# Gated attention weights: both top-2 weights from one tanh, folded into the probability matrix, with the DVE ordering rearranged to match

A Trainium2 kernel in raw Bass, reviewed for correctness before it was run.

## The reference

~~~python
import numpy as np
import jax
import jax.numpy as jnp
def _softmax(x, axis=-1):
    return jax.nn.softmax(x, axis=axis)
def _gelu(x):
    return jax.nn.gelu(x, approximate=True)
def _silu(x):
    return jax.nn.silu(x)
def _sigmoid(x):
    return jax.nn.sigmoid(x)
def _layernorm(x, axis=-1, eps=1e-05):
    m = jnp.mean(x, axis=axis, keepdims=True)
    v = jnp.var(x, axis=axis, keepdims=True)
    return (x - m) / jnp.sqrt(v + eps)
def _scatter_add(tgt, idx, src, axis=0):
    return tgt.at[idx].add(src)
def _segment_sum(src, seg, n):
    return jax.ops.segment_sum(src, seg, n)
kernel_name = 'mk_flamingo_gated_d1_seqx_r8_09de60'
def setup_inputs(seed: int=0):
    np.random.seed(seed)
    _w = jnp.asarray
    def _rec_inputs():
        import jax
        import jax.numpy as jnp
        _rk = jax.random.key(seed)
        x = -0.000125 + 0.9999 * jax.random.normal(jax.random.fold_in(_rk, 1), (8, 256, 256), jnp.float32)
        _lenS = 256 - jax.random.randint(jax.random.fold_in(_rk, 7), (8,), 0, max(1, 256 // 4) + 1, jnp.int32)
        _lenS2 = 64 - jax.random.randint(jax.random.fold_in(_rk, 8), (8,), 0, max(1, 64 // 4) + 1, jnp.int32)
        _ctx_2048P = jax.random.normal(jax.random.fold_in(_rk, 11), (8, 16, 256), jnp.float32)
        _ctx_2048c = jax.random.dirichlet(jax.random.fold_in(_rk, 511), 0.3 * jnp.ones((16,), jnp.float32), (8, 64))
        _ctx_2048t = jnp.einsum('bsk,bkd->bsd', _ctx_2048c, _ctx_2048P)
        _ctx_2048t = _ctx_2048t * jax.lax.rsqrt(jnp.mean(jnp.square(_ctx_2048t)) + 1e-12) * 0.953939
        ctx_2048 = 0.00222621 + 0.99962 * (_ctx_2048t + 0.3 * jax.random.normal(jax.random.fold_in(_rk, 611), (8, 64, 256), jnp.float32))
        itok_Sx4_0_63 = jax.random.randint(jax.random.fold_in(_rk, 12), (256, 4), 0, 64, jnp.int32)
        _g = jax.random.normal(jax.random.fold_in(_rk, 9001), (2, 1), jnp.float32)
        _g = jnp.sign(_g) * jnp.maximum(jnp.abs(_g), 1.0) + (_g == 0) * 1.0
        g_xattn = _g[0]
        g_ffn = _g[1]
        return (x, ctx_2048, itok_Sx4_0_63, g_xattn, g_ffn)
    x, ctx_2048, itok_Sx4_0_63, g_xattn, g_ffn = _rec_inputs()
    def _L0_xattn_setup():
        import math
        import jax, jax.numpy as jnp
        import numpy as np
        B, S, D, N, K, TOPK = (4, 512, 256, 64, 4, 2)
        key = jax.random.key(seed)
        k0, k1, k2, k3, k4 = jax.random.split(key, 5)
        token_states = jax.random.normal(k0, (B, S, D), dtype=jnp.float32)
        set_states = jax.random.normal(k1, (B, N, D), dtype=jnp.float32)
        desc_router = jax.random.normal(k2, (N, D), dtype=jnp.float32)
        token_to_sets = jax.random.randint(k3, (S, K), 0, N)
        bound = 1.0 / math.sqrt(D)
        W_q = jax.random.uniform(k4, (D, D), jnp.float32, -bound, bound)
        b_q = jnp.zeros((D,), jnp.float32)
        return {'token_states': token_states, 'set_states': set_states, 'desc_router': desc_router, 'W_q': W_q, 'b_q': b_q, 'token_to_sets': token_to_sets}
    _L0_xattn_all = _L0_xattn_setup()
    _L0_xattn_in = {k: v for k, v in _L0_xattn_all.items() if k in ('desc_router', 'W_q', 'b_q')}
    del _L0_xattn_all
    def _L0_ffn_setup():
        import jax, jax.numpy as jnp
        import numpy as np
        BLOCK_SIZE = 32
        HIDDEN_SIZE = 256
        MLP_DIM = 2048
        NVFP4_LUT = jnp.array([0.0, 0.5, 1.0, 1.5, 2.0, 3.0, 4.0, 6.0, 0.0, -0.5, -1.0, -1.5, -2.0, -3.0, -4.0, -6.0], dtype=jnp.float32)
        def dequant_nvfp4(W_packed, scales, block=BLOCK_SIZE):
            N = W_packed.shape[0]
            low = W_packed & 15
            high = W_packed >> 4 & 15
            idx = jnp.stack([low, high], axis=-1).reshape(N, -1)
            vals = NVFP4_LUT[idx]
            K = vals.shape[1]
            vals = vals.reshape(N, K // block, block) * scales[:, :, None]
            return vals.reshape(N, K)
        key = jax.random.key(seed)
        ks = jax.random.split(key, 7)
        x = jax.random.normal(ks[0], (4, 32, HIDDEN_SIZE), dtype=jnp.float32)
        gate_W_packed = jax.random.randint(ks[1], (MLP_DIM, HIDDEN_SIZE // 2), 0, 32, dtype=jnp.int32)
        gate_scales = jax.random.uniform(ks[2], (MLP_DIM, HIDDEN_SIZE // BLOCK_SIZE), dtype=jnp.float32) * 0.1 + 0.001
        up_W_packed = jax.random.randint(ks[3], (MLP_DIM, HIDDEN_SIZE // 2), 0, 32, dtype=jnp.int32)
        up_scales = jax.random.uniform(ks[4], (MLP_DIM, HIDDEN_SIZE // BLOCK_SIZE), dtype=jnp.float32) * 0.1 + 0.001
        down_W_packed = jax.random.randint(ks[5], (HIDDEN_SIZE, MLP_DIM // 2), 0, 32, dtype=jnp.int32)
        down_scales = jax.random.uniform(ks[6], (HIDDEN_SIZE, MLP_DIM // BLOCK_SIZE), dtype=jnp.float32) * 0.1 + 0.001
        return {'x': x, 'gate_W_packed': gate_W_packed, 'gate_scales': gate_scales, 'up_W_packed': up_W_packed, 'up_scales': up_scales, 'down_W_packed': down_W_packed, 'down_scales': down_scales}
    _L0_ffn_all = _L0_ffn_setup()
    _L0_ffn_in = {k: v for k, v in _L0_ffn_all.items() if k in ('gate_W_packed', 'gate_scales', 'up_W_packed', 'up_scales', 'down_W_packed', 'down_scales')}
    del _L0_ffn_all
    return {'x': x, 'ctx_2048': ctx_2048, 'itok_Sx4_0_63': itok_Sx4_0_63, 'g_xattn': g_xattn, 'g_ffn': g_ffn, 'L0_xattn_desc_router': _L0_xattn_in['desc_router'], 'L0_xattn_W_q': _L0_xattn_in['W_q'], 'L0_xattn_b_q': _L0_xattn_in['b_q'], 'L0_ffn_gate_W_packed': _L0_ffn_in['gate_W_packed'], 'L0_ffn_gate_scales': _L0_ffn_in['gate_scales'], 'L0_ffn_up_W_packed': _L0_ffn_in['up_W_packed'], 'L0_ffn_up_scales': _L0_ffn_in['up_scales'], 'L0_ffn_down_W_packed': _L0_ffn_in['down_W_packed'], 'L0_ffn_down_scales': _L0_ffn_in['down_scales']}
def reference(x, ctx_2048, itok_Sx4_0_63, g_xattn, g_ffn, L0_xattn_desc_router, L0_xattn_W_q, L0_xattn_b_q, L0_ffn_gate_W_packed, L0_ffn_gate_scales, L0_ffn_up_W_packed, L0_ffn_up_scales, L0_ffn_down_W_packed, L0_ffn_down_scales):
    import jax
    import jax.numpy as jnp
    def _L0_xattn_ref(token_states, set_states, desc_router, W_q, b_q, token_to_sets):
        import math
        import jax, jax.numpy as jnp
        import numpy as np
        B, S, D, N, K, TOPK = (4, 512, 256, 64, 4, 2)
        batch, seq_len, d = token_states.shape
        num_sets = set_states.shape[1]
        scale = 1.0 / math.sqrt(d)
        q = jnp.einsum('bsd,ed->bse', token_states, W_q) + b_q
        scores = jnp.einsum('bse,ne->bsn', q, desc_router) * scale
        valid = token_to_sets >= 0
        mask = ((token_to_sets[:, :, None] == jnp.arange(num_sets)[None, None, :]) & valid[:, :, None]).any(axis=1)
        neg_inf = jnp.array(-jnp.inf, scores.dtype)
        scores = jnp.where(mask[None, :, :], scores, neg_inf)
        topk_vals, topk_idx = jax.lax.top_k(scores, TOPK)
        b_i = jnp.arange(batch)[:, None, None]
        s_i = jnp.arange(seq_len)[None, :, None]
        scores = jnp.full_like(scores, neg_inf).at[b_i, s_i, topk_idx].set(topk_vals)
        weights = jax.nn.softmax(scores, axis=-1)
        return jnp.einsum('bsn,bnd->bsd', weights, set_states)
    def _L0_ffn_ref(x, gate_W_packed, gate_scales, up_W_packed, up_scales, down_W_packed, down_scales):
        import jax, jax.numpy as jnp
        import numpy as np
        BLOCK_SIZE = 32
        HIDDEN_SIZE = 256
        MLP_DIM = 2048
        NVFP4_LUT = jnp.array([0.0, 0.5, 1.0, 1.5, 2.0, 3.0, 4.0, 6.0, 0.0, -0.5, -1.0, -1.5, -2.0, -3.0, -4.0, -6.0], dtype=jnp.float32)
        def dequant_nvfp4(W_packed, scales, block=BLOCK_SIZE):
            N = W_packed.shape[0]
            low = W_packed & 15
            high = W_packed >> 4 & 15
            idx = jnp.stack([low, high], axis=-1).reshape(N, -1)
            vals = NVFP4_LUT[idx]
            K = vals.shape[1]
            vals = vals.reshape(N, K // block, block) * scales[:, :, None]
            return vals.reshape(N, K)
        B, S, H = x.shape
        xt = x.reshape(B * S, H)
        Wg = dequant_nvfp4(gate_W_packed, gate_scales)
        Wu = dequant_nvfp4(up_W_packed, up_scales)
        Wd = dequant_nvfp4(down_W_packed, down_scales)
        gate = jnp.einsum('th,nh->tn', xt, Wg)
        up = jnp.einsum('th,nh->tn', xt, Wu)
        gelu = jnp.tanh(0.7978845608028654 * (gate + 0.044715 * gate ** 3)) * gate * 0.5 + gate * 0.5
        inter = gelu * up
        out = jnp.einsum('tn,hn->th', inter, Wd)
        return out.reshape(B, S, H)
    x = x + jnp.tanh(g_xattn[0]) * _L0_xattn_ref(_layernorm(x, axis=-1), ctx_2048, L0_xattn_desc_router, L0_xattn_W_q, L0_xattn_b_q, itok_Sx4_0_63)
    x = x + jnp.tanh(g_ffn[0]) * _L0_ffn_ref(_layernorm(x, axis=-1), L0_ffn_gate_W_packed, L0_ffn_gate_scales, L0_ffn_up_W_packed, L0_ffn_up_scales, L0_ffn_down_W_packed, L0_ffn_down_scales)
    return x
_drawn_inputs = setup_inputs
def setup_inputs(seed=0):
    import zlib
    import numpy as np
    out = dict(_drawn_inputs(seed))
    spreads = {'L0_xattn_b_q': (0.0, 0.1)}
    factors = {}
    for name, (base, spread) in spreads.items():
        noise = np.random.default_rng([zlib.crc32(name.encode()), seed]).standard_normal(out[name].shape)
        drawn = base * np.exp(spread * noise) if base else spread * noise
        out[name] = jnp.asarray(drawn.astype(out[name].dtype))
    for name, factor in factors.items():
        out[name] = (out[name] * factor).astype(out[name].dtype)
    return out
~~~

## The kernel before

This version passed the check below.

Parts that the change does not touch are left out, as marked.

~~~python
from contextlib import ExitStack
import concourse.bass as bass
from concourse import mybir
ALU = mybir.AluOpType
ACT = mybir.ActivationFunctionType
AXIS = mybir.AxisListType
F32 = mybir.dt.float32
F32R = mybir.dt.float32r
BF16 = mybir.dt.bfloat16
I32 = mybir.dt.int32
U32 = mybir.dt.uint32
U8 = mybir.dt.uint8
F8E5 = mybir.dt.float8e5
P = 128
LN_EPS = 1e-5
MASKED = -3.0e38
GELU_CUBIC = 0.044715
GELU_SCALE = 0.7978845608028654
LOW_NIBBLES = 0x0F0F0F0F
CODE_BITS = 0x8E8E8E8E - (1 << 32)
FP4_SHIFT = 16384.0
def build_program(
# ... lines 23 to 38 left out
):
    BATCH, SEQ, D = x.shape
    SETS = ctx_sets.shape[1]
    PICKS = token_sets.shape[1]
    MLP = gate_packed.shape[0]
    KT = D // P
    HALVES = SEQ // P
    CB = 2
    CHUNKS = BATCH // CB
    ST = SEQ
    TOK = CB * ST
    UNITS = MLP // P
    STEPS = CHUNKS * UNITS
    PAIRS = UNITS // 2
    GROUPS = PAIRS // 2
    BLK = 32
    SEGS = 6
    CODES = SEGS * P
    NB = 2 * P // BLK
    GU = 4 * P
    RING = 2
    GU_RING = 3
    LAG = 2
    SCORE_SCALE = float(D) ** -0.5
# ... lines 63 to 66 left out
    AT_OUT = (12, 15)
# ... lines 68 to 74 left out
    with ExitStack() as stack:
        def sb(name, shape, dt=F32):
            return stack.enter_context(nc.sbuf_tensor(name, shape, dt))
        def psum(name, shape):
            return stack.enter_context(nc.psum_tensor(name, shape, F32))
        def sem(name):
            return stack.enter_context(nc.semaphore(name))
        x_sb = sb("x_sb", [P, BATCH, HALVES * D])
        ctx_sb = sb("ctx_sb", [SETS, BATCH, D])
        tok_sb = sb("tok_sb", [P, HALVES, PICKS], I32)
        router_sb = sb("router_sb", [SETS, D])
        wq_mean = sb("wq_mean", [P, KT])
        wq_mean_neg = sb("wq_mean_neg", [P, KT])
        bq_sb = sb("bq_sb", [P, KT])
        router_t = sb("router_t", [P, KT, SETS])
        score_w = sb("score_w", [P, KT, SETS])
        iota_i = sb("iota_i", [P, SETS], I32)
        iota_f = sb("iota_f", [P, SETS])
        allowed = sb("allowed", [P, HALVES, SETS])
        score_bias = sb("score_bias", [P, HALVES, SETS])
        gates_in = sb("gates_in", [P, 2])
        gates = sb("gates", [P, 2])
        half_gate = sb("half_gate", [P, 1])
        ident = sb("ident", [P, P])
        minus_half = sb("minus_half", [P, HALVES])
        stats_1 = sb("stats_1", [P, CB, HALVES, 6])
        moments_1 = sb("moments_1", [P, CB, HALVES, 2])
        var_1 = sb("var_1", [P, CB, HALVES])
        rstd_1 = sb("rstd_1", [P, CB, HALVES])
        stats_2 = sb("stats_2", [P, CB, HALVES, 6])
        moments_2 = sb("moments_2", [P, CB, HALVES, 2])
        var_2 = sb("var_2", [P, CB, HALVES])
        rstd_2 = sb("rstd_2", [P, CB, HALVES])
        x_t = sb("x_t", [P, CB, KT, ST])
        normed = sb("normed", [P, CB, HALVES, D])
        scores = sb("scores", [P, CB, HALVES, SETS])
        top8 = sb("top8", [P, CB, HALVES, 8])
        top8_at = sb("top8_at", [P, CB, HALVES, 8], U32)
        top2_at = sb("top2_at", [P, CB, HALVES, 2])
        lead = sb("lead", [P, CB, HALVES])
        lead_tanh = sb("lead_tanh", [P, CB, HALVES])
        ratio = sb("ratio", [P, CB, HALVES])
        first_weight = sb("first_weight", [P, CB, HALVES])
        second = sb("second", [P, CB, HALVES, SETS])
        probs = sb("probs", [P, CB, HALVES, SETS])
        probs_t = sb("probs_t", [SETS, CB, ST])
        out_t = sb("out_t", [P, KT, TOK])
        packed = sb("packed", [P, 2, 2, CODES], I32)
        scales_sb = sb("scales_sb", [P, PAIRS, SEGS, NB])
        code_bytes = sb("code_bytes", [P, 2, CODES // 4], I32)
        nibbles = sb("nibbles", [P, 2, CODES // 4], I32)
        code_bits = sb("code_bits", [P, 2, 2 * CODES // 4], I32)
        w_nat = sb("w_nat", [P, 2, 2 * CODES])
        w_hi = sb("w_hi", [P, UNITS, CODES], F32R)
        w_lo = sb("w_lo", [P, UNITS, CODES], F32R)
        xt_hi = sb("xt_hi", [P, 2, KT, TOK], F32R)
        xt_lo = sb("xt_lo", [P, 2, KT, TOK], F32R)
        act = sb("act", [P, RING, TOK])
        half_gu = sb("half_gu", [P, RING, TOK])
        wq_sb = half_gu[:, 0, :].rearrange("p (k d) -> p k d", k=KT)
        bq_wide = half_gu[:, 1, 0:KT * P].rearrange("p (k e) -> p k e", k=KT)
        hits = act[:, 0, :].rearrange("p (k h n) -> p k h n", k=PICKS, h=HALVES)
        warm_src = act[:, 1, 0:P].bitcast(BF16)
        act_hi = sb("act_hi", [P, RING, TOK], F32R)
        act_lo = sb("act_lo", [P, RING, TOK], F32R)
        gu_ps = psum("gu_ps", [P, GU_RING, TOK])
        acc_ps = psum("acc_ps", [P, KT, TOK])
        att_ps = psum("att_ps", [P, CB, TOK])
        dec_ps = psum("dec_ps", [P, GU])
        x_loaded = [sem(f"x_loaded{b}") for b in range(CB)]
# ... lines 145 to 171 left out
        scaled = sem("scaled")
        tile_turned = sem("tile_turned")
        hi_stored = sem("hi_stored")
        lo_stored = sem("lo_stored")
        attn = sem("attn")
        var_1_ready = sem("var_1_ready")
        rstd_1_ready = sem("rstd_1_ready")
        x_turned = sem("x_turned")
        x_t_copied = sem("x_t_copied")
        scores_done = sem("scores_done")
        scores_read = sem("scores_read")
        lead_ready = sem("lead_ready")
        ratio_ready = sem("ratio_ready")
        lead_tanh_ready = sem("lead_tanh_ready")
        probs_ready = sem("probs_ready")
        probs_turned = sem("probs_turned")
        probs_copied = sem("probs_copied")
        attended = sem("attended")
        var_2_ready = sem("var_2_ready")
        rstd_2_ready = sem("rstd_2_ready")
        normed_ready = sem("normed_ready")
        ln2_turned = sem("ln2_turned")
        xt_hi_ready = sem("xt_hi_ready")
        xt_lo_ready = sem("xt_lo_ready")
        gate_done = sem("gate_done")
# ... lines 197 to 215 left out
        def tile_after_gate(n):
            return tile_of(n + 2) if n % 2 == 1 and n + 2 < UNITS else None
        def tile_after_up(n):
            return tile_of(n + 2) if n % 2 == 0 and n + 2 < UNITS else None
        def tile_after_down(n):
            return down_tile_of(n + 2) if n % 2 == 1 and n + 2 < UNITS else None
        block = stack.enter_context(nc.Block())
        @block.sync
        def _(sp):
            def load_x(b0, b1, done):
                sp.dma_start(x_sb[:, b0:b1, :], x_v[:, b0:b1, :]).then_inc(done, 16)
            def load_rows(g, m):
                sp.dma_start(packed[:, g % 2, :, m * 2 * P:(m + 1) * 2 * P],
# ... lines 229 to 238 left out
            sp.dma_start(bq_sb[:, :], b_q.rearrange("(k p) -> p k", p=P),
                         allow_slow_non_contiguous=True).then_inc(small_loaded, 16)
            for i, g in enumerate((g_xattn, g_ffn)):
                sp.dma_start(gates_in[:, i:i + 1],
                             g.rearrange("(a b) -> a b", a=1).to_broadcast([P, 1])).then_inc(small_loaded, 16)
# ... lines 244 to 258 left out
            for b in range(BATCH):
                sp.wait_ge(out_ready, b + 1)
                sp.dma_start(out_v[:, b, :], x_sb[:, b, :]).then_inc(stored, 16)
            sp.wait_ge(stored, 16 * BATCH)
        @block.gpsimd
        def _(pool):
            pool.memset(warm_src[:, :], 0.0).then_inc(warm_made, 1)
            pool.memset(ident[:, :], 0.0).then_inc(ident_made, 1)
            pool.iota(iota_i[:, :], [[1, SETS]], base=0, channel_multiplier=0).then_inc(iota_made, 1)
            pool.wait_ge(ident_made, 1)
            pool.affine_select(out=ident[:, :], in_=ident[:, :], compare_op=ALU.not_equal, fill=1.0, base=0,
# ... lines 270 to 285 left out
            def scale_rows_of(r, i):
# ... lines 287 to 296 left out
                pool.tensor_tensor(w_nat[:, r % 2, i * GU:(i + 1) * GU].rearrange("p (b k) -> p b k", k=BLK // 2),
                                   codes, s, ALU.mult).then_inc(scaled, 1)
            def scale_down_of(r):
                codes = code_bits[:, r % 2, :].bitcast(F8E5).rearrange("p (i w) -> p i w", i=2)[:, :, GU:CODES].rearrange(
# ... lines 301 to 303 left out
                pool.tensor_tensor(w_nat[:, r % 2, 2 * GU:3 * GU].rearrange("p (i b k) -> p i b k", i=2, k=BLK // 2),
                                   codes, s, ALU.mult).then_inc(scaled, 1)
            def low_part(s):
                pool.wait_ge(inter_hi, s + 1)
# ... lines 308 to 314 left out
            pool.wait_ge(mask_made, 1)
            pool.tensor_tensor(hits[:, 0:2], hits[:, 0:2], hits[:, 2:4], ALU.add).then_inc(mask_made, 1)
            pool.wait_ge(mask_made, 2)
            pool.tensor_tensor(allowed[:, :, :], hits[:, 0], hits[:, 1], ALU.add).then_inc(mask_made, 1)
            root_1(1)
            scale_rows_of(0, 0)
# ... lines 321 to 342 left out
        def _(sc):
# ... lines 344 to 357 left out
            def tile_high(k):
                r, t = divmod(k, 3)
                sc.wait_ge(tile_turned, k + 1)
                if t < 2:
                    sc.activation(w_hi[:, 2 * r + t, 0:GU], dec_ps[:, :], ACT.Copy, scale=FP4_SHIFT).then_inc(hi_stored, 1)
                else:
                    sc.activation(w_hi[:, 2 * r:2 * r + 2, GU:CODES], dec_ps[:, :].rearrange("p (v w) -> p v w", v=2),
                                  ACT.Copy, scale=FP4_SHIFT).then_inc(hi_stored, 1)
            def half_of(b):
                return att_ps[:, b % CB, :].rearrange("p (k t) -> p k t", k=KT)
            def x_t_out(b):
                sc.wait_ge(x_turned, b + 1)
                sc.activation(x_t[:, b % CB, :, :], half_of(b), ACT.Copy).then_inc(x_t_copied, 1)
            def ratio_out(b):
                sc.wait_ge(lead_ready, b + 1)
                sc.activation(ratio[:, b % CB, :], lead[:, b % CB, :], ACT.Exp).then_inc(ratio_ready, 1)
                sc.activation(lead_tanh[:, b % CB, :], lead[:, b % CB, :], ACT.Tanh, scale=-0.5).then_inc(lead_tanh_ready, 1)
            def probs_out(b):
                sc.wait_ge(probs_turned, b + 1)
                sc.activation(probs_t[:, b % CB, :], att_ps[0:SETS, b % CB, 0:ST], ACT.Copy).then_inc(probs_copied, 1)
            def ln2_high(b):
                sc.wait_ge(ln2_turned, b + 1)
                at = b % CB * ST
                sc.activation(xt_hi[:, b // CB % 2, :, at:at + ST], half_of(b), ACT.Copy).then_inc(xt_hi_ready, 1)
            def acc_out(c, slices):
                sc.wait_ge(down_done, UNITS * (c + 1))
                if c > 0:
                    sc.wait_ge(out_turned, CB * c)
                for a in slices:
                    sc.activation(out_t[:, a, :], acc_ps[:, a, :], ACT.Copy, scale=gates[:, 1:2]).then_inc(acc_copied, 1)
            def square(s):
                sc.wait_ge(gate_done, s + 1)
                if s >= RING:
                    sc.wait_ge(inter_lo, s - RING + 1)
                sc.activation(act[:, s % RING, :], gu_ps[:, 2 * s % GU_RING, :], ACT.Square)
                if s >= RING:
                    sc.wait_ge(inter_done, s - RING + 1)
                sc.activation(half_gu[:, s % RING, :], gu_ps[:, 2 * s % GU_RING, :], ACT.Copy, scale=0.5).then_inc(halved, 1)
            def tanh(s):
                sc.wait_ge(cubic_done, s + 1)
# ... lines 398 to 403 left out
                sc.activation(act_hi[:, s % RING, :], act[:, s % RING, :], ACT.Copy).then_inc(inter_hi, 1)
            sc.wait_ge(router_turned, 1)
            sc.activation(router_t[:, :, :], acc_ps[:, 0, 0:KT * SETS].rearrange("p (k n) -> p k n", k=KT),
                          ACT.Copy).then_inc(router_copied, 1)
            x_t_out(0)
            sc.wait_ge(score_w_done, 1)
            sc.activation(score_w[:, :, :], acc_ps[:, 1, 0:KT * SETS].rearrange("p (k n) -> p k n", k=KT),
                          ACT.Copy, scale=SCORE_SCALE).then_inc(score_w_copied, 1)
            sc.wait_ge(small_loaded, 16 * 3)
            sc.activation(gates[:, :], gates_in[:, :], ACT.Tanh).then_inc(gates_ready, 1)
            compact(0)
            x_t_out(1)
            ratio_out(0)
            compact(1)
            probs_out(0)
            ratio_out(1)
            probs_out(1)
            tile_high(0)
            ln2_high(0)
            tile_high(1)
            ln2_high(1)
            tile_high(2)
            compact(2)
            for c in range(CHUNKS):
                for n in range(UNITS):
                    s = c * UNITS + n
                    if c == 0 and n > 0 and tile_after_down(n - 1) is not None:
                        tile_high(tile_after_down(n - 1))
                    square(s)
                    if c == 0 and tile_after_gate(n) is not None:
                        tile_high(tile_after_gate(n))
                    if s >= 1:
                        high_part(s - 1)
                    for b in next_sequences(c, n, SCORE):
                        x_t_out(b)
                    for b in next_sequences(c, n, PICK):
                        ratio_out(b)
                    for b in next_sequences(c, n, ATTEND):
                        probs_out(b)
                    for b in next_sequences(c, n, SPLIT_HI):
                        ln2_high(b)
                    tanh(s)
                    if c == 0 and tile_after_up(n) is not None:
                        tile_high(tile_after_up(n))
                    if c == 0 and n % 2 == 1 and (n + 5) // 2 < PAIRS:
                        compact((n + 5) // 2)
                    if c > 0 and n == LAG - 1:
                        acc_out(c - 1, range(KT))
            high_part(STEPS - 1)
            acc_out(CHUNKS - 1, range(KT - 1))
        @block.vector
        def _(dve):
            reached = {}
            def mark(done, ins):
                reached[done] = len(reached) + 1
                ins.then_inc(attn, 1)
            def after(done):
                dve.wait_ge(attn, reached[done])
            def half(b, h):
                return x_sb[:, b, h * D:(h + 1) * D]
            def input_stats(b):
                if b < CB:
# ... lines 466 to 470 left out
                for h in range(HALVES):
                    mark(("stats", b, h), dve.bn_stats(stats_1[:, b % CB, h, :], half(b, h)))
            def input_variance(b):
                for h in range(HALVES):
                    after(("stats", b, h))
                    mark(("moments", b, h), dve.bn_aggr(moments_1[:, b % CB, h, :], stats_1[:, b % CB, h, :]))
                after(("moments", b, HALVES - 1))
                dve.tensor_scalar(var_1[:, b % CB, :], moments_1[:, b % CB, :, 1], LN_EPS, None,
                                  ALU.add).then_inc(var_1_ready, 1)
            def read_scores(b):
                q = b % CB
                dve.wait_ge(scores_done, b + 1)
                dve.wait_ge(rstd_1_ready, b + 1)
                for h in range(HALVES):
                    i = dve.scalar_tensor_tensor(scores[:, q, h, :], att_ps[:, q, h * SETS:(h + 1) * SETS],
                                                 rstd_1[:, q, h:h + 1], score_bias[:, h, :], ALU.mult, ALU.add)
                i.then_inc(scores_read, 1)
            def find_top(b):
                q = b % CB
                dve.wait_ge(scores_read, b + 1)
                for h in range(HALVES):
                    i = dve.max(top8[:, q, h, :], scores[:, q, h, :])
                mark(("top8", b), i)
            def find_lead(b):
                q = b % CB
                after(("top8", b))
                dve.tensor_tensor(lead[:, q, :], top8[:, q, :, 1], top8[:, q, :, 0], ALU.subtract).then_inc(lead_ready, 1)
            def find_where(b):
                q = b % CB
                for h in range(HALVES):
                    i = dve.max_index(top8_at[:, q, h, :], top8[:, q, h, :], scores[:, q, h, :])
                mark(("top8_at", b), i)
                after(("top8_at", b))
                mark(("top2_at", b), dve.tensor_copy(top2_at[:, q, :, :], top8_at[:, q, :, 0:2]))
            def spread(b):
                q = b % CB
                dve.wait_ge(ratio_ready, b + 1)
                after(("top2_at", b))
                for h in range(HALVES):
                    mark(("second", b, h), dve.tensor_scalar(second[:, q, h, :], iota_f[:, :], top2_at[:, q, h, 1:2],
                                                             ratio[:, q, h:h + 1], ALU.is_equal, ALU.mult))
                for h in range(HALVES):
                    after(("second", b, h))
                    i = dve.scalar_tensor_tensor(probs[:, q, h, :], iota_f[:, :], top2_at[:, q, h, 0:1],
                                                 second[:, q, h, :], ALU.is_equal, ALU.add)
                i.then_inc(probs_ready, 1)
            def weigh(b):
                q = b % CB
                dve.wait_ge(lead_tanh_ready, b + 1)
                mark(("first_weight", b), dve.tensor_scalar(first_weight[:, q, :], lead_tanh[:, q, :], 1.0,
                                                            half_gate[:, 0:1], ALU.add, ALU.mult))
            def add_attention(b):
                q = b % CB
                dve.wait_ge(attended, b + 1)
                after(("first_weight", b))
                for h in range(HALVES):
                    mark(("x_updated", b, h), dve.scalar_tensor_tensor(
                        half(b, h), att_ps[:, q, h * D:(h + 1) * D], first_weight[:, q, h:h + 1], half(b, h),
                        ALU.mult, ALU.add))
            def update_stats(b):
                q = b % CB
                for h in range(HALVES):
                    after(("x_updated", b, h))
                    mark(("stats_2", b, h), dve.bn_stats(stats_2[:, q, h, :], half(b, h)))
            def update_variance(b):
                q = b % CB
                for h in range(HALVES):
                    after(("stats_2", b, h))
                    mark(("moments_2", b, h), dve.bn_aggr(moments_2[:, q, h, :], stats_2[:, q, h, :]))
                after(("moments_2", b, HALVES - 1))
                dve.tensor_scalar(var_2[:, q, :], moments_2[:, q, :, 1], LN_EPS, None, ALU.add).then_inc(var_2_ready, 1)
            def normalise(b):
                q = b % CB
                dve.wait_ge(rstd_2_ready, b + 1)
                if b >= CB:
                    dve.wait_ge(ln2_turned, b - CB + 1)
                for h in range(HALVES):
                    dve.tensor_scalar(normed[:, q, h, :].rearrange("p (i j) -> p i j", i=2),
                                      half(b, h).rearrange("p (j i) -> p i j", i=2),
                                      moments_2[:, q, h, 0:1], rstd_2[:, q, h:h + 1],
                                      ALU.subtract, ALU.mult).then_inc(normed_ready, 1)
            def ln2_low(b):
                dve.wait_ge(xt_hi_ready, b + 1)
                at = b % CB * ST
                dve.tensor_tensor(xt_lo[:, b // CB % 2, :, at:at + ST],
                                  att_ps[:, b % CB, :].rearrange("p (k t) -> p k t", k=KT),
                                  xt_hi[:, b // CB % 2, :, at:at + ST].bitcast(F32), ALU.subtract).then_inc(xt_lo_ready, 1)
            def add_output(b):
                dve.wait_ge(out_turned, b + 1)
                dve.tensor_tensor(x_sb[:, b, :], att_ps[:, b % CB, :], x_sb[:, b, :], ALU.add).then_inc(out_ready, 1)
            def unpack(r, stage):
                both = nibbles[:, :, :].rearrange("p i w -> p (i w)")
                words = code_bytes[:, r % 2, :]
                if stage == 0:
                    dve.wait_ge(compacted, r + 1)
                    if r > 0:
                        dve.wait_ge(unpacked, r)
                    dve.tensor_scalar(nibbles[:, 0, :], words, LOW_NIBBLES, None, ALU.bitwise_and)
                    dve.tensor_scalar(nibbles[:, 1, :], words, 4, LOW_NIBBLES,
                                      ALU.logical_shift_right, ALU.bitwise_and).then_inc(lined_up, 1)
# ... lines 571 to 580 left out
            def tile_low(k):
                r, t = divmod(k, 3)
                dve.wait_ge(hi_stored, k + 1)
                if t < 2:
                    dve.scalar_tensor_tensor(w_lo[:, 2 * r + t, 0:GU], dec_ps[:, :], FP4_SHIFT,
                                             w_hi[:, 2 * r + t, 0:GU].bitcast(F32), ALU.mult,
                                             ALU.subtract).then_inc(lo_stored, 1)
                else:
                    dve.scalar_tensor_tensor(w_lo[:, 2 * r:2 * r + 2, GU:CODES],
                                             dec_ps[:, :].rearrange("p (v w) -> p v w", v=2), FP4_SHIFT,
                                             w_hi[:, 2 * r:2 * r + 2, GU:CODES].bitcast(F32), ALU.mult,
                                             ALU.subtract).then_inc(lo_stored, 1)
            def cubic(s):
                dve.wait_ge(halved, s + 1)
                a = act[:, s % RING, :]
                dve.scalar_tensor_tensor(a, a, 1.0 / GELU_CUBIC, half_gu[:, s % RING, :], ALU.add,
                                         ALU.mult).then_inc(cubic_done, 1)
            def gate_up(s):
                dve.wait_ge(up_done, s + 1)
                dve.wait_ge(cubic_done, s + 1)
                h = half_gu[:, s % RING, :]
                dve.tensor_tensor(h, gu_ps[:, (2 * s + 1) % GU_RING, :], h, ALU.mult).then_inc(gated_up, 1)
            def combine(s):
                dve.wait_ge(tanh_done, s + 1)
                dve.wait_ge(gated_up, s + 1)
                a = act[:, s % RING, :]
                dve.scalar_tensor_tensor(a, a, 1.0, half_gu[:, s % RING, :], ALU.add, ALU.mult).then_inc(inter_done, 1)
            dve.wait_ge(wq_loaded, 16)
            mark("wq_mean", dve.tensor_reduce(wq_mean[:, :], wq_sb[:, :, :], AXIS.X, ALU.add))
            after("wq_mean")
            mark("wq_mean_neg", dve.tensor_scalar(wq_mean_neg[:, :], wq_mean[:, :], -1.0 / D, None, ALU.mult))
            after("wq_mean_neg")
            for e in range(KT):
                dve.tensor_scalar(wq_sb[:, e, :], wq_sb[:, e, :], wq_mean_neg[:, e:e + 1], None,
                                  ALU.add).then_inc(wq_centered, 1)
            input_stats(0)
            dve.wait_ge(iota_made, 1)
            dve.wait_ge(tokens_loaded, 16)
            dve.tensor_tensor(hits[:, :, :, :], tok_sb[:, :, :].rearrange("p h k -> p k h").unsqueeze(3)
                              .to_broadcast([P, PICKS, HALVES, SETS]),
                              iota_i[:, :].unsqueeze(1).unsqueeze(1).to_broadcast([P, PICKS, HALVES, SETS]),
                              ALU.is_equal).then_inc(mask_made, 1)
            input_variance(0)
            mark("iota_f", dve.tensor_copy(iota_f[:, :], iota_i[:, :]))
            input_stats(1)
            dve.wait_ge(mask_made, 3)
            dve.tensor_scalar(allowed[:, :, :], allowed[:, :, :], 0.5, MASKED, ALU.is_lt, ALU.mult).then_inc(mask_made, 1)
            dve.wait_ge(mask_made, 4)
            dve.wait_ge(bias_done, 1)
            cb = acc_ps[:, 1, KT * SETS:(KT + 1) * SETS].unsqueeze(1).to_broadcast([P, HALVES, SETS])
            mark("score_bias", dve.scalar_tensor_tensor(score_bias[:, :, :], cb, SCORE_SCALE, allowed[:, :, :],
                                                        ALU.mult, ALU.add))
            after("score_bias")
            read_scores(0)
            find_top(0)
            find_lead(0)
            find_where(0)
            dve.wait_ge(gates_ready, 1)
            mark("half_gate", dve.tensor_scalar(half_gate[:, :], gates[:, 0:1], 0.5, None, ALU.mult))
            spread(0)
            for stage in range(3):
                unpack(0, stage)
            after("half_gate")
            weigh(0)
            input_variance(1)
            add_attention(0)
            update_stats(0)
            update_variance(0)
            read_scores(1)
            find_top(1)
            find_lead(1)
            normalise(0)
            find_where(1)
            spread(1)
            tile_low(0)
            ln2_low(0)
            weigh(1)
            unpack(1, 0)
            add_attention(1)
            update_stats(1)
            update_variance(1)
            unpack(1, 1)
            tile_low(1)
            unpack(1, 2)
            normalise(1)
            ln2_low(1)
            tile_low(2)
            for c in range(CHUNKS):
                for n in range(UNITS):
                    s = c * UNITS + n
                    if c == 0 and n > 0 and tile_after_down(n - 1) is not None:
                        tile_low(tile_after_down(n - 1))
                    for b in next_sequences(c, n, SPLIT_LO):
# ... lines 674 to 677 left out
                        update_variance(b)
                    for b in next_sequences(c, n, CENTER):
                        normalise(b)
                    for b in next_sequences(c, n, STATS_1):
                        input_stats(b)
                        input_variance(b)
                    for b in next_sequences(c, n, PICK):
                        read_scores(b)
                        find_top(b)
                        find_lead(b)
                    for b in next_sequences(c, n, WEIGH):
                        find_where(b)
                        spread(b)
                        weigh(b)
                    if c == 0 and n % 2 == 0 and n // 2 + 2 < PAIRS:
                        for stage in range(3):
                            unpack(n // 2 + 2, stage)
                    cubic(s)
                    if c == 0 and tile_after_gate(n) is not None:
                        tile_low(tile_after_gate(n))
                    gate_up(s)
                    combine(s)
                    if c == 0 and tile_after_up(n) is not None:
                        tile_low(tile_after_up(n))
                    if c > 0 and n in AT_OUT:
                        add_output((c - 1) * CB + AT_OUT.index(n))
            dve.wait_ge(down_done, STEPS)
            dve.wait_ge(out_turned, CB * (CHUNKS - 1))
            dve.tensor_scalar(out_t[:, KT - 1, :], acc_ps[:, KT - 1, :], gates[:, 1:2], None,
                              ALU.mult).then_inc(acc_copied, 1)
            for b in range((CHUNKS - 1) * CB, BATCH):
                add_output(b)
        @block.tensor
        def _(pe):
            def warm(times):
                for _ in range(times):
                    pe.matmul(gu_ps[:, 2, 0:256], warm_src[:, 0:P], warm_src[:, :], start=True, stop=True)
            def turn_router():
                pe.wait_ge(ident_made, 2)
                pe.wait_ge(router_loaded, 16)
                for k in range(KT):
                    i = pe.transpose(acc_ps[:, 0, k * SETS:(k + 1) * SETS], router_sb[:, k * P:(k + 1) * P],
                                     ident[0:SETS, 0:SETS])
                i.then_inc(router_turned, 1)
            def fold_router():
                pe.wait_ge(router_copied, 1)
                pe.wait_ge(wq_centered, KT)
                for k in range(KT):
                    for e in range(KT):
                        i = pe.matmul(acc_ps[:, 1, k * SETS:(k + 1) * SETS], wq_sb[:, e, k * P:(k + 1) * P],
                                      router_t[:, e, :], start=(e == 0), stop=(e == KT - 1))
                i.then_inc(score_w_done, 1)
            def fold_bias():
                pe.wait_ge(bq_spread, 1)
                pe.wait_ge(score_w_copied, 1)
                for e in range(KT):
                    i = pe.matmul(acc_ps[:, 1, KT * SETS:(KT + 1) * SETS], bq_wide[:, e, :], router_t[:, e, :],
                                  start=(e == 0), stop=(e == KT - 1))
                i.then_inc(bias_done, 1)
            def turn_x(b):
# ... lines 738 to 744 left out
                for h in range(HALVES):
                    for k in range(KT):
                        at = k * ST + h * P
                        i = pe.transpose(att_ps[:, b % CB, at:at + P],
                                         x_sb[:, b, h * D + k * P:h * D + (k + 1) * P], ident[:, :])
# ... lines 750 to 759 left out
            def turn_probs(b):
                pe.wait_ge(probs_ready, b + 1)
                for h in range(HALVES):
                    i = pe.transpose(att_ps[0:SETS, b % CB, h * P:(h + 1) * P], probs[:, b % CB, h, :], ident[:, :])
# ... lines 764 to 781 left out
            def turn_tile(k):
# ... lines 783 to 793 left out
                i.then_inc(tile_turned, 1)
            def project(c, n, m, into, tok=slice(0, TOK)):
                first, last = True, (KT - 1, 2)
                for k in range(KT):
# ... lines 798 to 802 left out
            def gate(s):
# ... lines 804 to 808 left out
                if s >= 2:
                    pe.wait_ge(gated_up, s - 1)
                project(c, n, 0, gu_ps[:, 2 * s % GU_RING, :]).then_inc(gate_done, 1)
            def up(s):
                c, n = divmod(s, UNITS)
                if s >= 1:
                    pe.wait_ge(halved, s)
                project(c, n, 1, gu_ps[:, (2 * s + 1) % GU_RING, :]).then_inc(up_done, 1)
            def down(s):
                c, n = divmod(s, UNITS)
# ... lines 819 to 832 left out
            def turn_output(b):
# ... lines 834 to 838 left out
                for h in range(HALVES):
                    for a in range(KT):
                        at = h * D + a * P
                        t = (b % CB * HALVES + h) * P
                        i = pe.transpose(att_ps[:, b % CB, at:at + P], out_t[:, a, t:t + P], ident[:, :])
                i.then_inc(out_turned, 1)
            pe.wait_ge(warm_made, 1)
# ... lines 846 to 849 left out
            turn_x(1)
            fold_bias()
            score(0)
            warm(8)
            turn_probs(0)
            attend(0)
            score(1)
            turn_tile(0)
            turn_probs(1)
            attend(1)
            turn_tile(1)
            turn_normed(0)
            first, second_half = slice(0, ST), slice(ST, TOK)
            pe.wait_ge(lo_stored, 1)
            pe.wait_ge(xt_lo_ready, 1)
            project(0, 0, 0, gu_ps[:, 0, :], first)
            turn_normed(1)
            project(0, 0, 1, gu_ps[:, 1, :], first)
            pe.wait_ge(lo_stored, 2)
            project(0, 1, 0, gu_ps[:, 2, :], first)
            turn_tile(2)
            pe.wait_ge(xt_lo_ready, 2)
            project(0, 0, 0, gu_ps[:, 0, :], second_half).then_inc(gate_done, 1)
            project(0, 0, 1, gu_ps[:, 1, :], second_half).then_inc(up_done, 1)
            project(0, 1, 0, gu_ps[:, 2, :], second_half).then_inc(gate_done, 1)
            for c in range(CHUNKS):
                for n in range(UNITS):
                    s = c * UNITS + n
                    if s >= 2:
                        gate(s)
                    if c == 0 and tile_after_gate(n) is not None:
                        turn_tile(tile_after_gate(n))
                    if s >= 1:
                        up(s)
                    if c == 0 and tile_after_up(n) is not None:
                        turn_tile(tile_after_up(n))
                    if s >= LAG:
# ... lines 887 to 895 left out
                    for b in next_sequences(c, n, CENTER):
                        turn_normed(b)
                    if c == 0 and tile_after_down(n) is not None:
                        turn_tile(tile_after_down(n))
                    if c > 0 and n in AT_OUT:
# ... lines 901 to 905 left out
_INS = ["x", "ctx_2048", "itok_Sx4_0_63", "g_xattn", "g_ffn", "L0_xattn_desc_router", "L0_xattn_W_q", "L0_xattn_b_q",
        "L0_ffn_gate_W_packed", "L0_ffn_gate_scales", "L0_ffn_up_W_packed", "L0_ffn_up_scales",
        "L0_ffn_down_W_packed", "L0_ffn_down_scales"]
_OUTS = [((8, 256, 256), "float32")]
def kernel(**inputs):
# ... lines 911 to 916 left out
    for name in _INS:
        a = _np.ascontiguousarray(inputs[name])
        arrays[f"in_{name}_dram"] = a
        args.append(nc.dram_tensor(f"in_{name}_dram", a.shape, _mybir.dt.from_np(a.dtype), kind="ExternalInput").ap())
    for i, (shape, dtype) in enumerate(_OUTS):
        dt = _mybir.dt.from_np(_np.dtype(dtype))
        args.append(nc.dram_tensor(f"out_{i}_dram", shape, dt, kind="ExternalOutput").ap())
# ... lines 924 to 928 left out
~~~

## The change

The two softmax weights of the top-2 selection are both derived from one tanh of half the score gap, so the Exp activation and its semaphore go away. The half-gate tile gains a second column holding minus half the gate. `weigh` can then produce gate-scaled `w_first` and `w_second`, and `spread` places them into `probs`. Since the gate and the normalisation are already in `probs`, the residual update becomes one full-width add from PSUM instead of two per-half scaled adds.

~~~diff
--- before.py
+++ after.py
@@ -93,9 +93,9 @@
         allowed = sb("allowed", [P, HALVES, SETS])
         score_bias = sb("score_bias", [P, HALVES, SETS])
         gates_in = sb("gates_in", [P, 2])
         gates = sb("gates", [P, 2])
-        half_gate = sb("half_gate", [P, 1])
+        half_gate = sb("half_gate", [P, 2])
         ident = sb("ident", [P, P])
         minus_half = sb("minus_half", [P, HALVES])
         stats_1 = sb("stats_1", [P, CB, HALVES, 6])
         moments_1 = sb("moments_1", [P, CB, HALVES, 2])
@@ -112,11 +112,12 @@
         top8_at = sb("top8_at", [P, CB, HALVES, 8], U32)
         top2_at = sb("top2_at", [P, CB, HALVES, 2])
         lead = sb("lead", [P, CB, HALVES])
         lead_tanh = sb("lead_tanh", [P, CB, HALVES])
-        ratio = sb("ratio", [P, CB, HALVES])
-        first_weight = sb("first_weight", [P, CB, HALVES])
+        w_first = sb("w_first", [P, CB, HALVES])
+        w_second = sb("w_second", [P, CB, HALVES])
         second = sb("second", [P, CB, HALVES, SETS])
+        first = sb("first", [P, CB, HALVES, SETS])
         probs = sb("probs", [P, CB, HALVES, SETS])
         probs_t = sb("probs_t", [SETS, CB, ST])
         out_t = sb("out_t", [P, KT, TOK])
         packed = sb("packed", [P, 2, 2, CODES], I32)
@@ -180,9 +181,8 @@
         x_t_copied = sem("x_t_copied")
         scores_done = sem("scores_done")
         scores_read = sem("scores_read")
         lead_ready = sem("lead_ready")
-        ratio_ready = sem("ratio_ready")
         lead_tanh_ready = sem("lead_tanh_ready")
         probs_ready = sem("probs_ready")
         probs_turned = sem("probs_turned")
         probs_copied = sem("probs_copied")
@@ -367,11 +367,10 @@
                 return att_ps[:, b % CB, :].rearrange("p (k t) -> p k t", k=KT)
             def x_t_out(b):
                 sc.wait_ge(x_turned, b + 1)
                 sc.activation(x_t[:, b % CB, :, :], half_of(b), ACT.Copy).then_inc(x_t_copied, 1)
-            def ratio_out(b):
+            def lead_out(b):
                 sc.wait_ge(lead_ready, b + 1)
-                sc.activation(ratio[:, b % CB, :], lead[:, b % CB, :], ACT.Exp).then_inc(ratio_ready, 1)
                 sc.activation(lead_tanh[:, b % CB, :], lead[:, b % CB, :], ACT.Tanh, scale=-0.5).then_inc(lead_tanh_ready, 1)
             def probs_out(b):
                 sc.wait_ge(probs_turned, b + 1)
                 sc.activation(probs_t[:, b % CB, :], att_ps[0:SETS, b % CB, 0:ST], ACT.Copy).then_inc(probs_copied, 1)
@@ -412,12 +411,12 @@
             sc.wait_ge(small_loaded, 16 * 3)
             sc.activation(gates[:, :], gates_in[:, :], ACT.Tanh).then_inc(gates_ready, 1)
             compact(0)
             x_t_out(1)
-            ratio_out(0)
+            lead_out(0)
             compact(1)
             probs_out(0)
-            ratio_out(1)
+            lead_out(1)
             probs_out(1)
             tile_high(0)
             ln2_high(0)
             tile_high(1)
@@ -436,9 +435,9 @@
                         high_part(s - 1)
                     for b in next_sequences(c, n, SCORE):
                         x_t_out(b)
                     for b in next_sequences(c, n, PICK):
-                        ratio_out(b)
+                        lead_out(b)
                     for b in next_sequences(c, n, ATTEND):
                         probs_out(b)
                     for b in next_sequences(c, n, SPLIT_HI):
                         ln2_high(b)
@@ -501,37 +500,33 @@
                     i = dve.max_index(top8_at[:, q, h, :], top8[:, q, h, :], scores[:, q, h, :])
                 mark(("top8_at", b), i)
                 after(("top8_at", b))
                 mark(("top2_at", b), dve.tensor_copy(top2_at[:, q, :, :], top8_at[:, q, :, 0:2]))
-            def spread(b):
-                q = b % CB
-                dve.wait_ge(ratio_ready, b + 1)
-                after(("top2_at", b))
-                for h in range(HALVES):
-                    mark(("second", b, h), dve.tensor_scalar(second[:, q, h, :], iota_f[:, :], top2_at[:, q, h, 1:2],
-                                                             ratio[:, q, h:h + 1], ALU.is_equal, ALU.mult))
-                for h in range(HALVES):
-                    after(("second", b, h))
-                    i = dve.scalar_tensor_tensor(probs[:, q, h, :], iota_f[:, :], top2_at[:, q, h, 0:1],
-                                                 second[:, q, h, :], ALU.is_equal, ALU.add)
-                i.then_inc(probs_ready, 1)
             def weigh(b):
                 q = b % CB
                 dve.wait_ge(lead_tanh_ready, b + 1)
-                mark(("first_weight", b), dve.tensor_scalar(first_weight[:, q, :], lead_tanh[:, q, :], 1.0,
-                                                            half_gate[:, 0:1], ALU.add, ALU.mult))
+                dve.tensor_scalar(w_second[:, q, :], lead_tanh[:, q, :], -1.0, half_gate[:, 1:2], ALU.add, ALU.mult)
+                mark(("weights", b), dve.tensor_scalar(w_first[:, q, :], lead_tanh[:, q, :], 1.0, half_gate[:, 0:1],
+                                                       ALU.add, ALU.mult))
+            def spread(b):
+                q = b % CB
+                after(("weights", b))
+                for h in range(HALVES):
+                    mark(("second", b, h), dve.tensor_scalar(second[:, q, h, :], iota_f[:, :], top2_at[:, q, h, 1:2],
+                                                             w_second[:, q, h:h + 1], ALU.is_equal, ALU.mult))
+                for h in range(HALVES):
+                    mark(("first", b, h), dve.tensor_scalar(first[:, q, h, :], iota_f[:, :], top2_at[:, q, h, 0:1],
+                                                            w_first[:, q, h:h + 1], ALU.is_equal, ALU.mult))
+                after(("first", b, HALVES - 1))
+                dve.tensor_tensor(probs[:, q, :, :], first[:, q, :, :], second[:, q, :, :], ALU.add).then_inc(probs_ready, 1)
             def add_attention(b):
                 q = b % CB
                 dve.wait_ge(attended, b + 1)
-                after(("first_weight", b))
-                for h in range(HALVES):
-                    mark(("x_updated", b, h), dve.scalar_tensor_tensor(
-                        half(b, h), att_ps[:, q, h * D:(h + 1) * D], first_weight[:, q, h:h + 1], half(b, h),
-                        ALU.mult, ALU.add))
+                mark(("x_updated", b), dve.tensor_tensor(x_sb[:, b, :], att_ps[:, q, :], x_sb[:, b, :], ALU.add))
             def update_stats(b):
                 q = b % CB
-                for h in range(HALVES):
-                    after(("x_updated", b, h))
+                after(("x_updated", b))
+                for h in range(HALVES):
                     mark(("stats_2", b, h), dve.bn_stats(stats_2[:, q, h, :], half(b, h)))
             def update_variance(b):
                 q = b % CB
                 for h in range(HALVES):
@@ -635,14 +630,15 @@
             find_top(0)
             find_lead(0)
             find_where(0)
             dve.wait_ge(gates_ready, 1)
-            mark("half_gate", dve.tensor_scalar(half_gate[:, :], gates[:, 0:1], 0.5, None, ALU.mult))
+            for i, half_of in enumerate((0.5, -0.5)):
+                mark("half_gate", dve.tensor_scalar(half_gate[:, i:i + 1], gates[:, 0:1], half_of, None, ALU.mult))
+            after("half_gate")
+            weigh(0)
             spread(0)
             for stage in range(3):
                 unpack(0, stage)
-            after("half_gate")
-            weigh(0)
             input_variance(1)
             add_attention(0)
             update_stats(0)
             update_variance(0)
@@ -650,12 +646,12 @@
             find_top(1)
             find_lead(1)
             normalise(0)
             find_where(1)
+            weigh(1)
             spread(1)
             tile_low(0)
             ln2_low(0)
-            weigh(1)
             unpack(1, 0)
             add_attention(1)
             update_stats(1)
             update_variance(1)
@@ -686,10 +682,10 @@
                         find_top(b)
                         find_lead(b)
                     for b in next_sequences(c, n, WEIGH):
                         find_where(b)
+                        weigh(b)
                         spread(b)
-                        weigh(b)
                     if c == 0 and n % 2 == 0 and n // 2 + 2 < PAIRS:
                         for stage in range(3):
                             unpack(n // 2 + 2, stage)
                     cubic(s)
@@ -858,16 +854,16 @@
             turn_probs(1)
             attend(1)
             turn_tile(1)
             turn_normed(0)
-            first, second_half = slice(0, ST), slice(ST, TOK)
+            first_half, second_half = slice(0, ST), slice(ST, TOK)
             pe.wait_ge(lo_stored, 1)
             pe.wait_ge(xt_lo_ready, 1)
-            project(0, 0, 0, gu_ps[:, 0, :], first)
+            project(0, 0, 0, gu_ps[:, 0, :], first_half)
             turn_normed(1)
-            project(0, 0, 1, gu_ps[:, 1, :], first)
+            project(0, 0, 1, gu_ps[:, 1, :], first_half)
             pe.wait_ge(lo_stored, 2)
-            project(0, 1, 0, gu_ps[:, 2, :], first)
+            project(0, 1, 0, gu_ps[:, 2, :], first_half)
             turn_tile(2)
             pe.wait_ge(xt_lo_ready, 2)
             project(0, 0, 0, gu_ps[:, 0, :], second_half).then_inc(gate_done, 1)
             project(0, 0, 1, gu_ps[:, 1, :], second_half).then_inc(up_done, 1)
~~~

## The check

The check is the build for the chip, then a run in the instruction-level simulator with its race detector on. The run must end, and the outputs must be finite and agree with the reference within bounds. The ways it can end:

A. it passes
B. a data race: two accesses to the same memory (SBUF, PSUM or DRAM) that nothing orders, a PSUM bank conflict among them
C. a semaphore race: a wait that different increments can meet, or an increment or clear that is not ordered with a wait and can change what the wait sees
D. deadlock or hang: instructions wait on each other for ever, whether the build finds the cycle, the simulator stops, or the run times out
E. NaN or inf turns up in an output or on the way
F. wrong values: finite, but they differ from the reference by more than the check allows
G. a read of memory that was never written or still holds another tile's data, or an access out of bounds
H. the build refuses the kernel: no space, an operand or instruction that the hardware rules do not allow, or a check of the builder such as low-precision accumulation
I. the chip stops the program with an error

## The review, before the run

**Numerics.** `lead` is second minus first, and `lead_tanh = tanh(-lead/2)`. `w_first = (t+1)·0.5g` and `w_second = (t-1)·(-0.5g) = 0.5g(1-t)`. These are the gated two-way softmax weights. Safe.

**Shapes and names.** `x_sb[:, b, :]` and `att_ps[:, q, :]` are both 512 wide, with one PSUM input. `half_gate` is `[P, 2]` and both columns are written. The PE slice is renamed `first_half`, so it no longer collides with the tile `first`. Safe.

**Cross-engine ordering.**
- ACT writes `lead_tanh` and `weigh` waits `lead_tanh_ready >= b + 1`, with one increment per sequence.
- `lead` is reused only after that wait.
- `probs` goes to PE through `probs_ready`, one increment per sequence. Its reuse follows the `attended` wait.
- DVE now waits for `lead_tanh_ready` where it waited for `ratio_ready`, so no new cycle appears.

**Same-engine ordering on DVE.** This rests on `mark` and `after`. `mark` records `reached[done] = len(reached) + 1` and increments `attn`. The recorded value equals the semaphore count only while every key is new.

The change calls `mark("half_gate", ...)` twice in `for i, half_of in enumerate((0.5, -0.5))`, with the same key. Counting the visible marks before it:
- `wq_mean` 1, `wq_mean_neg` 2
- stats of 0: 3–4, moments of 0: 5–6
- `iota_f` 7, stats of 1: 8–9, `score_bias` 10
- `top8` 11, `top8_at` 12, `top2_at` 13

The first `half_gate` records 14. The second overwrites it with 15, and `attn` reaches 15. `after("half_gate")` waits for 15, which is correct. However, the dictionary has only 14 entries, so every later mark records one less than its true count.

| Mark | Recorded | True `attn` count |
|---|---|---|
| `("weights", 0)` | 15 | 16 |
| `("second", 0, 0)`, `("second", 0, 1)` | 16, 17 | 17, 18 |
| `("first", 0, 0)`, `("first", 0, 1)` | 18, 19 | 19, 20 |
| `("moments", 1, 1)` | 21 | 22 |
| `("x_updated", 0)` | 22 | 23 |

Consequences:
- `after(("weights", 0))` waits for 15, already delivered by `half_gate`. The reads of `w_second[:, q, h:h + 1]` and `w_first[:, q, h:h + 1]` as per-partition scalars are ordered with neither write. The `w_second` write has no increment of its own and relied on this wait.
- `after(("first", b, HALVES - 1))` waits for 19, the half-0 write. The `probs` add reads half 1 of `first` straight after the instruction that writes it.
- `input_variance(1)` reads both halves of `moments_1` with only half 0 awaited.
- `update_stats(0)` waits for 22 while the single `x_sb` add completes at 23, so `bn_stats` reads the updated row unordered.

The slip persists for the rest of the DVE stream, because nothing restores the count.

Program order on DVE does not close this. The Trainium skill's VectorE page says the drain between ops does not make a same-engine read-after-write safe without a semaphore, and it names a `[P,1]` scalar operand read stale. The kernel's existing self-waits, such as `dve.wait_ge(scores_read, b + 1)` in `find_top`, show that it depends on explicit ordering.

The waits are too low rather than too high, so nothing hangs. All `attn` increments and waits sit on DVE in order, so the semaphore itself is not ambiguous. The data accesses are what is unordered. If the simulator computes in issue order the values would still agree, so the race detector should speak first.

**Least trusted place:** the repeated `mark("half_gate", ...)` and the first wait on a key recorded after it, `after(("weights", b))`.

Chances: A 6%, B 88%, C 2%, D 1%, E 0.5%, F 1.5%, G 0.5%, H 0.5%, I 0%.

Forecast: B.

## The result

The version failed with a data race.

~~~text
RaceCondition: Single-core race (core 0)
READ(w_second) without proper synchronization with prior op WRITE(w_second) which is DVE instruction #26, but this READ is only synchronized with DVE instructions through #25.
Prior Instruction I-1228 : DVE TensorScalarPtr wait:S[lead_tanh_ready]>=1 out=[dt.float32@w_second_set:[[4, 128], [1, 2]]] in=[dt.float32@lead_tanh_set:[[4, 128], [1, 2]], -1, dt.float32@half_gate_set+1:[[2, 128], [1, 1]]] op0=AluOpType.add reverse0=False op1=AluOpType.mult reverse1=False apply_transpose=False is_tensor_scalar_addr=False is_scalar_tensor_tensor=False is_tensor_tensor_scan=False negate_second_output=False 
Current Instruction I-1231 : DVE TensorScalarPtr wait:S[attn]>=15 out=[dt.float32@second_set:[[256, 128], [1, 64]]] in=[dt.float32@iota_f_set:[[64, 128], [1, 64]], dt.float32@top2_at_set+1:[[8, 128], [1, 1]], dt.float32@w_second_set:[[4, 128], [1, 1]]] op0=AluOpType.is_equal reverse0=False op1=AluOpType.mult reverse1=False apply_transpose=False is_tensor_scalar_addr=False is_scalar_tensor_tensor=False is_tensor_tensor_scan=False negate_second_output=False  update:S[attn]++1
~~~

## The repair

A later version passed the same check. Against the failing version:

~~~diff
--- before.py
+++ after.py
@@ -625,21 +625,21 @@
             cb = acc_ps[:, 1, KT * SETS:(KT + 1) * SETS].unsqueeze(1).to_broadcast([P, HALVES, SETS])
             mark("score_bias", dve.scalar_tensor_tensor(score_bias[:, :, :], cb, SCORE_SCALE, allowed[:, :, :],
                                                         ALU.mult, ALU.add))
             after("score_bias")
             read_scores(0)
             find_top(0)
             find_lead(0)
             find_where(0)
             dve.wait_ge(gates_ready, 1)
-            for i, half_of in enumerate((0.5, -0.5)):
-                mark("half_gate", dve.tensor_scalar(half_gate[:, i:i + 1], gates[:, 0:1], half_of, None, ALU.mult))
-            after("half_gate")
+            for i, factor in enumerate((0.5, -0.5)):
+                mark(("half_gate", i), dve.tensor_scalar(half_gate[:, i:i + 1], gates[:, 0:1], factor, None, ALU.mult))
+            after(("half_gate", 1))
             weigh(0)
             spread(0)
             for stage in range(3):
                 unpack(0, stage)
             input_variance(1)
             add_attention(0)
             update_stats(0)
             update_variance(0)
             read_scores(1)
~~~

## Why

**The fault.** `mark` numbers completions by counting dictionary keys: `reached[done] = len(reached) + 1`, followed by `ins.then_inc(attn, 1)`. That number equals the value `attn` will reach only if every earlier mark used a new key. The change broke this with two calls under one key:

`for i, half_of in enumerate((0.5, -0.5)):`
`mark("half_gate", dve.tensor_scalar(half_gate[:, i:i + 1], ...))`

Thirteen marks come before it: two for `wq_mean`, four for sequence 0's stats and moments, one for `iota_f`, two for sequence 1's stats, one for `score_bias`, then `top8`, `top8_at` and `top2_at`. The first `half_gate` mark records 14. The second finds 14 entries, records 15 over the same key, and raises `attn` to 15. The recorded 15 is right, but the dictionary still holds 14 entries.

The next new key, `("weights", 0)`, therefore also records 15, while its instruction raises `attn` to 16. In `spread(0)`, `after(("weights", b))` becomes a wait for 15. That is the `wait:S[attn]>=15` in the message.

**How the message follows.** Counting DVE instructions in code order, without waits:

- centring `wq_sb`: 1 to 4
- `input_stats(0)`: 5 and 6
- `hits`: 7
- `input_variance(0)`: 8 to 10
- `iota_f`: 11
- `input_stats(1)`: 12 and 13
- `allowed`: 14
- `score_bias`: 15
- `read_scores(0)`: 16 and 17
- `find_top(0)`: 18 and 19
- `find_lead(0)`: 20
- `find_where(0)`: 21 to 23
- the two `half_gate` writes: 24 and 25
- the `w_second` write: 26

A wait for 15 covers the second `half_gate` write, number 25, and nothing later. The `w_second` write has no increment of its own; it relied on the mark of the `w_first` write that follows it. The first `second` instruction then reads `w_second[:, q, h:h + 1]`, and the detector stops there.

**The repair.** The keys become `("half_gate", i)`, so they record 14 and 15 as two entries. `("weights", 0)` then records 16, the value its instruction really produces, and every later mark is correct again. `after(("half_gate", 1))` is the matching change of name and still waits for 15. The wait for 16 falls on the `w_first` write, which follows the `w_second` write on the same in-order engine, and the passing run shows the detector accepts that.

This is a cure and not a silencing: no access was removed, and the existing waits now ask for the right counts. Renaming `half_of` to `factor` has nothing to do with the fault.

**Not settled.** The tool reports one pair. The same off-by-one leaves later waits one short, for example `after(("first", b, HALVES - 1))`, `after(("moments", b, HALVES - 1))` for sequence 1 and `after(("x_updated", b))`. That they would be reported too follows from the arithmetic but was not run. Whether the failing version's values would have differed from the reference is not shown.

## On a chip

It can do harm, though perhaps not at the reported pair. The Trainium skill's VectorE page (perf modes) says the drain does not make a same-engine read-after-write safe, but that one intervening DVE op removed the stale read, and the `w_first` write sits between the `w_second` write and its read. Some other unguarded reads, such as the `probs` add directly after the last `first` write, have nothing between them and could read stale data; no chip run is shown.

## The review in hindsight

The review was right, in both the cause and the letter. The deciding step was treating `reached[done] = len(reached) + 1` as valid only "while every key is new", then numbering the marks up to the repeated key. Its table gave 15 recorded against 16 true for `("weights", 0)`, and the message's `wait:S[attn]>=15` confirms it. It also saw that the `w_second` write carries no increment and that a wait one too low races instead of hanging.

There is one real flaw, in the support and not in the forecast. It cited the skill's stale `[P,1]` scalar operand as what makes these reads unsafe, without noting that the same passage says one intervening DVE op removed the effect. `weigh` issues the `w_first` write between the `w_second` write and the first `second` instruction. The stronger hardware argument lies in the adjacent pairs the review also listed, such as the `probs` add after the half-1 write of `first`.

## What to carry to other kernels

When a helper derives a semaphore count from the size of a dictionary, check that every key is used exactly once: a repeated key advances the semaphore but not the dictionary, and the waits on keys recorded after it come out one short for each repeat. Look for this whenever a single marked instruction becomes a loop. Also find the writes that carry no increment of their own, since they lean on a later instruction's mark and can lose their ordering when that mark's number is too low. Program order on VectorE does not replace the wait.
